# A change to a kernel

A Trainium2 kernel in raw Bass for eight cores. Each change is traced through the code before it is run; then its result is given, and at the end why.

## The inputs

From the reference program:

~~~python
kernel_name = 'mk_recurrent_d1_jaxref_1024_9c03bb'
def setup_inputs(seed: int = 0):
    np.random.seed(seed)
    _w = jnp.asarray
    def _L0_attn_setup():
        import jax, jax.numpy as jnp
        import numpy as np
        EMBED_DIM = 1024
        NUM_HEADS = 16
        HEAD_DIM = EMBED_DIM // NUM_HEADS
        BATCH = 2
        SEQ = 2048
        key = jax.random.key(seed)
        ks = jax.random.split(key, 9)
        f16 = jnp.float16
        def w(k):
            return (jax.random.normal(k, (EMBED_DIM, EMBED_DIM), dtype=jnp.float32) * 0.02).astype(f16)
        def b(k):
            return (jax.random.normal(k, (EMBED_DIM,), dtype=jnp.float32) * 0.02).astype(f16)
        hidden = (jax.random.normal(ks[0], (BATCH, SEQ, EMBED_DIM), dtype=jnp.float32) * 0.5).astype(f16)
        return {'hidden_states': hidden, 'wq': w(ks[1]), 'bq': b(ks[2]), 'wk': w(ks[3]), 'bk': b(ks[4]), 'wv': w(ks[5]), 'bv': b(ks[6]), 'wo': w(ks[7]), 'bo': b(ks[8])}
    _L0_attn_in = _L0_attn_setup()
    def _L0_ffn_setup():
        import jax, jax.numpy as jnp
        import numpy as np
        R = 64
        key = jax.random.key(seed)
        k1, k2, k3 = jax.random.split(key, 3)
        B, S, D_IN, D_OUT = (8, 4096, 1024, 1024)
        x = jax.random.normal(k1, (B, S, D_IN), dtype=jnp.float32)
        weight = jax.random.normal(k2, (D_OUT, D_IN), dtype=jnp.float32) * (1.0 / np.sqrt(D_IN))
        disha = jax.random.normal(k3, (R, D_OUT), dtype=jnp.float32) * 0.01
        return {'x': x, 'weight': weight, 'disha': disha}
    _L0_ffn_in = _L0_ffn_setup()
    _d = {
        "L0_attn_hidden_states": _L0_attn_in["hidden_states"],
        "L0_attn_wq": _L0_attn_in["wq"],
        "L0_attn_bq": _L0_attn_in["bq"],
        "L0_attn_wk": _L0_attn_in["wk"],
        "L0_attn_bk": _L0_attn_in["bk"],
        "L0_attn_wv": _L0_attn_in["wv"],
        "L0_attn_bv": _L0_attn_in["bv"],
        "L0_attn_wo": _L0_attn_in["wo"],
        "L0_attn_bo": _L0_attn_in["bo"],
        "L0_ffn_weight": _L0_ffn_in["weight"],
        "L0_ffn_disha": _L0_ffn_in["disha"],
    }
    _x0 = _d["L0_attn_hidden_states"]
    _d["L0_attn_hidden_states"] = jax.random.normal(jax.random.fold_in(jax.random.key(seed), 1), (8, 2048, 1024), dtype=_x0.dtype)
    del _x0
    return _d
~~~

## The kernel

This version passes the check below. Parts that the changes do not touch are left out, as marked.

~~~python
import numpy as np
import concourse.bass as bass
import concourse.mybir as mybir
from concourse.bass_utils import run_bass_kernel_spmd
from contextlib import ExitStack
F32 = mybir.dt.float32
F16 = mybir.dt.float16
AF = mybir.ActivationFunctionType
ALU = mybir.AluOpType
T, E, H, D = 2048, 1024, 16, 64
NP = 128
NTT = T // NP
ECH = E // NP
NTC = 4
NPAIR = H // 2
QW = 32
NPF = 8
LOG_SET = "natural_log_exp_and_others"
EXP_SET = "exp_and_others"
def fills():
    out = []
    for tc in range(NTC):
        for p in range(NPAIR):
            out += [(tc, p, [(sc, 0, 0)]) for sc in range(4 * tc + 1)]
            out.append((tc, p, [(4 * tc + 1, NP, NP), (4 * tc + 3, 3 * NP, 0)]))
            out.append((tc, p, [(4 * tc + 2, 2 * NP, 2 * NP)]))
    return out
FILLS = fills()
BS = [(f, f + 1) for f in range(0, len(FILLS), 2)]
FIRST = {}
LAST = {}
for _f, (_tc, _p, _units) in enumerate(FILLS):
    FIRST.setdefault((_tc, _p), _f)
    LAST[_tc, _p] = _f
def lowest(f):
    return min(col for _, _, col in FILLS[f][2])
def diagonal(f):
    tc, p, units = FILLS[f]
    cols = [col for sc, off, col in units if sc >= 4 * tc]
    return (min(cols), max(cols) + NP) if cols else None
def kq(tc, *pairs):
    return [(k, tc, p) for p in pairs for k in "KQ"]
GSPLIT = 18
def mix(a, b):
    keyed = [((i + 0.5) / len(a), 0, x) for i, x in enumerate(a)] + [((i + 0.5) / len(b), 1, x) for i, x in enumerate(b)]
    return [x for _, _, x in sorted(keyed, key=lambda y: y[:2])]
def tile_order():
    v = {(c, h): [("V", t, h) for t in range(4 * c, 4 * c + 4)] for c in range(NTC) for h in range(2)}
    g = [("G", t, h) for t in range(NTT) for h in range(2)]
    o = [("O", t, h) for t in range(NTT) for h in range(2)]
    out = v[0, 0] + kq(0, 0)
    out += kq(0, 1, 2) + v[0, 1] + kq(0, 3, 4, 5, 6, 7) + v[1, 0] + kq(1, 0, 1)
    out += kq(1, 2) + mix(kq(1, 3) + v[1, 1] + kq(1, 4, 5, 6, 7), g[0:8]) + v[2, 0] + kq(2, 0, 1)
    out += mix(kq(2, 2, 3) + v[2, 1] + kq(2, 4, 5, 6, 7), g[8:10]) + mix(g[10:GSPLIT] + v[3, 0], []) + kq(3, 0, 1)
    out += mix(kq(3, 2, 3) + v[3, 1] + kq(3, 4), g[GSPLIT:]) + kq(3, 5, 6, 7) + o
    return out
PACE = {0: 20.0, 1: 9.7, 2: 7.6, 3: 5.33}
ADD_BY_POOL = (24, 26, 28)
EARLY = [("V", 2, 0), ("V", 3, 0)]
WINDOW = 4
LANDED = [(0.25, 4.0), (0.33, 4.2), (0.58, 7.2), (0.83, 8.3), (1.33, 9.8), (1.58, 10.6), (2.08, 12.8), (2.33, 13.9), (2.9, 15.7)]
WARM = 12
def chunks(t):
    return ECH + (t[0] == "O" and t[1] >= 12)
class Plan:
    def __init__(self):
        self.tiles = tile_order()
        self.order = {e: [] for e in ("PE", "ACT", "DVE", "POOL", "SP")}
        self.free = dict.fromkeys(self.order, 0.0)
        self.done = {}
# ... lines 71 to 73 left out
        self.before = {}
        self.number = {}
        self.held = [None] * 8
        self.open = []
        self.next_s = self.next_pv = 0
        self.left = list(range(len(self.tiles)))
        self.chunks = 0
        self.quota, due = [], 0.0
        for f, _ in BS:
            self.quota.append(due)
            due += PACE[FILLS[f][0]]
        self.side_work()
        self.walk()
    def job(self, engine, token, us, rank, *after):
        self.waiting[engine].append([rank, len(self.waiting[engine]), token, us, list(after)])
    def side_work(self):
        job = self.job
# ... lines 91 to 107 left out
        for tt in range(NTT):
            if tt >= 12:
                after = kq(3, *range(NPAIR)) + [(k, t, h) for k in "VG" for t in range(12, 16) for h in range(2)]
            elif tt >= 4:
                after = [("ADD", 2 * tt - 8), ("ADD", 2 * tt - 7)]
            else:
                after = [("LNA", 12 + tt)]
            job("SP", ("XR", tt), 0.45, 20, *after)
        for m in range(2 * NTT):
            job("SP", ("STO", m), 0.45, 10, ("ADD", m))
        for tt in range(NTT):
# ... lines 119 to 124 left out
            else:
                job("POOL", ("RSTD", tt), 1.0, 0.5, ("STAT", tt))
            job("DVE", ("LNA", tt), 0.55, -2 if tt < 4 else 19 + tt, ("LNR" if tt < 4 else "RSTD", tt),
                *([("T", tt - 2, 1) if tt - 2 < 4 else ("XT", tt - 2)] if tt >= 2 else []))
            if tt < 4:
                job("ACT", ("EVT", tt, 0), 0.62, 0, ("T", tt, 0))
                job("DVE", ("EVT", tt, 1), 0.45, -1.5, ("T", tt, 1))
        job("ACT", ("SET",), 1.3, 1, ("EVT", 3, 0), ("LNR", 3))
        job("DVE", ("BQ",), 0.2, 0.6, ("CST",), ("LNA", 1))
        job("DVE", ("D2H",), 0.7, 21, ("D2",))
        for i in range(2 * ECH):
            job("DVE", ("WEFF", i), 0.75, 22, ("WL", i), ("D2H",))
        for f in range(len(FILLS)):
            job("ACT", ("E", f), 0.09 + 2 * (512 - lowest(f)) * 0.82e-3, 2 + f * 1e-4, ("S", f),
                *([("PV", f - NPF)] if f >= NPF else [("SET",)]))
            if diagonal(f):
                job("POOL", ("MASK", f), 0.16 + (diagonal(f)[1] - diagonal(f)[0]) * 4.4e-3, f * 1e-4, ("E", f))
        for k in range(32):
            tc, p = k // 8, k % 8
            rank = -1 + k * 1e-3
            job("DVE", ("N1", k), 0.4, rank, ("PV", LAST[tc, p]))
            job("DVE", ("N2", k), 0.8, rank, ("N1", k))
            job("DVE", ("N3", k), 0.7, rank, ("N2", k))
            job("DVE", ("N4", k), 0.72, rank, ("N3", k))
        g_before = []
        for n, t in enumerate(self.tiles):
            kind, i, j = t
            if kind in "KQV":
                if kind in "KQ" and i == 0:
                    job("ACT", ("EV",) + t, 0.66, 1 + n * 1e-3, t, ("BQ",))
                else:
                    job("DVE", ("EV",) + t, 0.75, n * 1e-3, t, *([("BV",)] if kind == "V" else []), *([("LNA", 3)] if kind == "V" and i < 3 and j == 0 else []))
            elif kind == "G":
                job("ACT", ("TH", i, j), 0.64, 1 + n * 1e-3, t, *g_before[-2:-1])
                job("DVE", ("GM", i, j), 0.72, n * 1e-3, ("TH", i, j))
                g_before.append(("GM", i, j))
            else:
                m = 2 * i + j
                if m < 24:
                    job("DVE", ("OM", m), 0.72, n * 1e-3, t, ("BO",), *([("STO", m - 4)] if m >= 4 else [("EV", "Q", 3, 7)]))
                    job("DVE", ("OG", m), 0.72, n * 1e-3, ("OM", m), ("GM", i, j))
                    job("DVE", ("ADD", m), 0.72, n * 1e-3, ("OG", m), ("XR", i))
                else:
                    job("DVE", ("OM", m), 0.72, n * 1e-3, t, ("GM", i, j), ("EV", "Q", 3, 7))
                    if m in ADD_BY_POOL:
                        job("POOL", ("ADD", m), 1.25, 4 + m * 1e-3, ("OM", m), ("XR", i))
                    else:
                        job("DVE", ("ADD", m), 0.72, n * 1e-3, ("OM", m), ("XR", i))
    def ready(self, after):
        t = 0.0
        for a in after:
            if a not in self.done:
                return None
            t = max(t, self.done[a])
        return t
    def pick(self, engine):
        best, first = None, None
        known = []
        for at, w in enumerate(self.waiting[engine]):
            t = self.ready(w[4])
            if t is not None:
# ... lines 186 to 188 left out
        for t, rank, nth, at in known:
            if t <= first + 0.02 and (best is None or (rank, nth) < best[:2]):
                best = (rank, nth, at)
        return (first, best[2]) if best else None
    def tile_needs(self, t, ec):
        kind, i, j = t
        half = ec // 4
        if kind == "V":
            return [("EVT", i, half) if i < 4 else ("XT", i), ("WV", j, half)]
        if kind in "KQ":
            return [("EVT", x, half) if x < 4 else ("XT", x) for x in range(4 * i, 4 * i + 4)] + [("WQK", 8 * i + j)]
        if kind == "G":
            return [("EVT", i, half) if i < 4 else ("XT", i), ("WEFF", 2 * ECH - 1)]
        e = ec - (i >= 12)
        return [("WO",), ("N4", 8 * (i // 4) + e)] if e >= 0 else [("BO",)]
    def pe_choices(self):
        out = []
        now = self.free["PE"]
        def add(rank, what, on, after, slack):
            t = self.ready(after)
            if t is not None:
                out.append((max(now, t + slack), rank, what, on))
        taken = {self.bank[x] for x, _ in self.open}
        n, half = divmod(self.number.get("T", 0), 2)
        if n < 4:
            add(0, "T", (n, half), [("LNA", n), ("CST",)] + ([("EVT", n - 2, half)] if n >= 2 else []), 0.1)
        b = self.next_s
        if b < len(BS):
            after = [("EV", x) + FILLS[f][:2] for f in BS[b] for x in "KQ"]
            early = 0.0
            if b:
                after += [("E", f) for f in BS[b - 1]]
                if all(a in self.done for a in after):
                    early = min(0.225, self.done[after[-1]] - self.done[after[-2]])
            add(1 if self.chunks >= self.quota[b] else 4, "S", b, after, 0.1 - early)
        f = self.next_pv
        if f < len(FILLS):
            tc, p, units = FILLS[f]
            after = [("MASK" if diagonal(f) else "E", f)]
            after += [("EV", "V", sc, p // 4) for sc, _, _ in units]
            if f == FIRST[tc, p] and 8 * tc + p:
                after.append(("N4", 8 * tc + p - 1))
            elif f == 0:
                after += [("EV",) + t for t in EARLY]
            add(2, "PV", f, after, 0.2)
        for n, ec in self.open:
            add(3, "MM", n, self.tile_needs(self.tiles[n], ec), 0.1)
        for place, n in enumerate(self.left[:WINDOW]):
            t = self.tiles[n]
            banks = range(6) if self.next_s == len(BS) else range(2)
            if t in EARLY:
                banks = [6 + EARLY.index(t)]
            for k in banks:
                if k not in taken:
                    after = self.tile_needs(t, 0)
                    if self.held[k] is not None:
                        after.append(self.held[k])
                    if 2 <= k < 6:
                        after.append(("E", len(FILLS) - 1))
                    if t[0] == "G" and t[1] < 13 and t[1] > 0:
                        c = (t[1] - 1) // 4
                        after += [x for x in kq(c, *range(8))] + [(w, t[1] - 1, h) for w in "VG" for h in range(2)]
                    add(3.5 + place * 0.02 + k * 0.002, "NEW", (n, k), after, 0.1)
        return out
    def pe_run(self, start, what, on):
        o = self.order["PE"]
        gap = start - self.free["PE"]
        if o and gap > 0.3 and len(self.bank) < 3:
            o.append(("W", int(gap / 0.24)))
        if what == "T":
            o.append(("T",) + on)
            self.number["T"] = 2 * on[0] + on[1] + 1
            self.free["PE"] = start + 0.23
            self.done[("T",) + on] = start + 0.4
        elif what == "S":
            o.append(("S", on))
            us = 0.11
            for f in BS[on]:
                us += sum(512 - off for _, off, _ in FILLS[f][2]) / 2400
                self.done["S", f] = start + us + 0.15
            self.free["PE"] = start + us + 0.11
            self.next_s += 1
        elif what == "PV":
            o.append(("PV", on))
            _, _, units = FILLS[on]
            us = (sum(512 - off for _, off, _ in units) + (128 if lowest(on) else 256)) / 2400
            self.free["PE"] = start + us
            self.done["PV", on] = start + us + 0.2
            self.next_pv += 1
        else:
            if what == "NEW":
                n, k = on
                self.bank[n] = k
                self.before[n] = self.held[k]
                self.open.append([n, 0])
                self.left.remove(n)
            else:
                n = on
            x = next(x for x in self.open if x[0] == n)
            o.append(("MM", n, x[1]))
            self.free["PE"] = start + 0.2165
            self.chunks += 1
            x[1] += 1
            if x[1] == chunks(self.tiles[n]):
                self.open.remove(x)
                t = self.tiles[n]
                self.done[t] = start + 0.2165 + 0.2
                self.held[self.bank[n]] = {"G": ("GM",) + t[1:], "O": ("OM", 2 * t[1] + t[2])}.get(t[0], ("EV",) + t)
    def walk(self):
        while True:
# ... lines 299 to 307 left out
            if not starts:
                break
            engine = min(starts, key=lambda e: starts[e] if e == "PE" else starts[e][0])
            if engine == "PE":
                c = min((c for c in choices if c[0] <= first + 0.01), key=lambda c: c[1])
                self.pe_run(c[0], c[2], c[3])
                continue
            start, at = starts[engine]
            _, _, token, us, _ = self.waiting[engine].pop(at)
            self.order[engine].append(token)
            if engine == "DVE" and token[0] in ("ADD", "OG", "WEFF"):
                start = self.locked = max(start, self.free["POOL"])
                self.locked += us
            elif engine == "POOL":
                start = max(start, self.locked)
            self.free[engine] = start + us
            if engine == "SP":
                mb = self.sizes[token[0]]
                queued = self.dma_free > start + us
                self.dma_free = max(start + us, self.dma_free) + mb / 0.247
                self.done[token] = self.dma_free + (3.0 if queued else 2.0)
                if token[0] in ("WL", "D2"):
                    self.done[token] += 4.0 if token[0] == "D2" else 1.5
                self.loaded += mb
                if self.loaded < LANDED[-1][0]:
                    self.done[token] = float(np.interp(self.loaded, *zip(*LANDED)))
            else:
                self.done[token] = start + us
        assert not any(self.waiting.values()), {e: w[:3] for e, w in self.waiting.items()}
        assert not self.left and self.next_pv == len(FILLS) and not self.open
def build_program():
    nc = bass.Bass("TRN2", target_bir_lowering=False)
    plan = Plan()
    TILES = plan.tiles
    x_d = nc.dram_tensor("x", [T, E], F16, kind="ExternalInput").ap()
    wqk_d = nc.dram_tensor("wqk", [NPAIR, NP, 2 * ECH * NP], F16, kind="ExternalInput").ap()
    wv_d = nc.dram_tensor("wv", [2, NP, ECH, 512], F16, kind="ExternalInput").ap()
    wo_d = nc.dram_tensor("wo", [NP, ECH, E], F16, kind="ExternalInput").ap()
    wT_d = nc.dram_tensor("wT", [E, E], F32, kind="ExternalInput").ap()
    disha_d = nc.dram_tensor("disha", [64, E], F32, kind="ExternalInput").ap()
    bv_d = nc.dram_tensor("bv", [NP, E], F16, kind="ExternalInput").ap()
    bo_d = nc.dram_tensor("bo", [NP, E], F16, kind="ExternalInput").ap()
    cst_d = nc.dram_tensor("cst", [NP, 2 * NP + 2 * ECH], F16, kind="ExternalInput").ap()
    out_d = nc.dram_tensor("out", [T, E], F32, kind="ExternalOutput").ap()
    base = (nc.sbuf_base + 31) // 32 * 32
    top = nc.sbuf_top
    used = 0
    def at(name, shape, dtype, off=None):
        nonlocal used
        per = int(np.prod(shape[1:])) * mybir.dt.size(dtype)
        if off is None:
            off = used
            used += (per + 31) // 32 * 32
        assert base + off + per <= top, (name, off, per, top - base)
        return nc.alloc_sbuf_tensor_at(name, shape, dtype, offset=base + off)
    KT = at("KT", [NP, ECH, T], F16)
    V = at("V", [NP, NTT, E], F16)
    XG = at("XG", [NP, NTT + 1, ECH, NP], F16)
    o_QA = used
    QA = [at(f"QA{i}", [NP, ECH, 512], F16) for i in range(NTC - 1)]
# ... lines 368 to 375 left out
    PT = at("PT", [NP, NPF, 2, 512], F16)
# ... lines 377 to 381 left out
    R = at("R", [NP, 512], F32)
# ... lines 383 to 402 left out
    def out_buffer(m):
        return xb[m % 4] if m < 24 else xb[4 + m - 24]
    def gate(tt, h):
        if tt < 13:
            return XG[:, tt, 4 * h:4 * h + 4, :].rearrange("p a b -> p (a b)")
        return (xn[0], xn[1], G15)[tt - 13][:, h * 512:(h + 1) * 512]
    def residual(tt):
        return XG[:, tt + 1, :, :].rearrange("p a b -> p (a b)") if tt >= 12 else xin[tt % 4][:]
    def keys(tc, ec):
        return XG[:, 4 * tc + 1:4 * tc + 5, ec, :]
    def nth(engine, kind):
        return {t[1:]: i + 1 for i, t in enumerate(x for x in plan.order[engine] if x[0] == kind)}
# ... lines 415 to 422 left out
    last_use = max(v for (k, i, j), v in n_tile.items() if k in "KQ" and i == 3 or k in "VG" and i >= 12)
# ... lines 424 to 427 left out
    with ExitStack() as ctx:
        e = ctx.enter_context
        PSS = e(nc.psum_tensor("PSS", [NP, 4, 512], F32))
        PSO = e(nc.psum_tensor("PSO", [NP, 512], F32))
        PSR = e(nc.psum_tensor("PSR", [NP, 512], F32))
        PSF = e(nc.psum_tensor("PSF", [NP, 2, 512], F32))
        sem = lambda n: e(nc.semaphore(n))
# ... lines 435 to 449 left out
        s_s, s_exp, s_mask, s_pv = sem("s_s"), sem("s_exp"), sem("s_mask"), sem("s_pv")
# ... lines 451 to 455 left out
        def ps(n):
            b = plan.bank[n]
            return PSF[:, b, :] if b < 2 else PSS[:, b - 2, :] if b < 6 else (PSO, PSR)[b - 6][:]
        psT = [PSS.ap().bitcast(F16)[:, i, 0:512] for i in range(4)]
        def tri(blocks):
            return bass.AP(cst.ap().tensor, cst.ap().offset + NP, [list(cst.ap().ap[0]), [0, 2], [0, blocks], [1, NP]])
        @block.sync
        def sync_program(sp):
            for t in plan.order["SP"]:
# ... lines 465 to 476 left out
                elif t[0] == "WQK":
                    c = t[1]
                    if c >= 3:
                        sp.wait_ge(s_tile, max(n_tile[k, (c - 3) // 8, (c - 3) % 8] for k in "KQ"))
                    sp.dma_start(out=wqk[c % 3][:], in_=wqk_d[c % 8].rearrange(
                        "p (a e o) -> p a e o", a=2, e=ECH)).then_inc(s_wqk[c % 3], 16)
                elif t[0] == "D2":
                    sp.wait_ge(s_tile, n_tile["K", 0, 2])
# ... lines 485 to 491 left out
                        sp.wait_ge(s_tile, n_tile["Q", 0, 2])
# ... lines 493 to 497 left out
                elif t[0] == "WO":
                    sp.wait_ge(s_tile, max(n_tile["G", NTT - 1, h] for h in range(2)))
                    sp.dma_start(out=wo[:], in_=wo_d).then_inc(s_wo, 16)
                elif t[0] == "BO":
                    sp.wait_ge(s_ev["V"], 2 * NTT)
                    sp.dma_start(out=bob[:], in_=bo_d).then_inc(s_bo, 16)
                elif t[0] == "XR":
# ... lines 505 to 511 left out
                    else:
                        sp.wait_ge(s_addv, max(n_add[2 * (tt - 4) + h] for h in range(2)))
                    sp.dma_start(out=xin[tt % 4][:], in_=x_d[tt * NP:(tt + 1) * NP, :]).then_inc(s_x[tt % 4], 16)
                elif t[0] == "STO":
# ... lines 516 to 527 left out
        def tensor_program(pe):
            seen = {}
            def fresh(name, v):
                if seen.get(name, 0) >= v:
                    return False
                seen[name] = v
                return True
            def bank_free(who):
                t = plan.before[who]
                if t is None:
                    return
                if t[0] == "GM":
                    if fresh("gm", n_gm[t[1:]]):
                        pe.wait_ge(s_gm, n_gm[t[1:]])
                elif t[0] == "OM":
                    if fresh("om", n_om[t[1:]]):
                        pe.wait_ge(s_om, n_om[t[1:]])
                else:
                    evicted(*t[1:])
            def evicted(kind, i, j):
                if (kind, i, j) in n_eva:
                    if fresh("eva", n_eva[kind, i, j]):
                        pe.wait_ge(s_eva, n_eva[kind, i, j])
                elif fresh("ev" + kind, n_ev[kind][i, j]):
                    pe.wait_ge(s_ev[kind], n_ev[kind][i, j])
            def tokens(tt, half):
                if tt < 4:
                    if fresh(("evt", half), tt + 1):
                        pe.wait_ge(s_evt[half], tt + 1)
                elif fresh(("xt", tt % 4), 16 * (tt // 4)):
                    pe.wait_ge(s_xt[tt % 4], 16 * (tt // 4))
# ... lines 559 to 565 left out
            for t in plan.order["PE"]:
# ... lines 567 to 578 left out
                elif t[0] == "MM":
                    _, n, ec = t
                    kind, i, j = TILES[n]
                    if ec == 0:
                        bank_free(n)
                        if 2 <= plan.bank[n] < 6 and fresh("exp", len(FILLS)):
                            pe.wait_ge(s_exp, len(FILLS))
                        if kind in "KQ":
                            c = 8 * i + j
# ... lines 588 to 596 left out
                    if ec % 4 == 0 and kind in "VG":
                        tokens(i, ec // 4)
                    if ec % 4 == 0 and kind in "KQ":
                        for tt in range(4 * i, 4 * i + 4):
                            tokens(tt, ec // 4)
                    if kind == "V" and ec % 4 == 0 and fresh(("wv", j, ec), 16):
                        pe.wait_ge(s_wv[j][ec // 4], 16)
                    if kind == "O" and e >= 0 and fresh("nrm", 8 * (i // 4) + e + 1):
                        pe.wait_ge(s_nrm, 8 * (i // 4) + e + 1)
                    if kind == "V":
# ... lines 607 to 611 left out
                    elif kind == "G":
                        l, r = XG[:, i + 1, ec, :], Weff[:, ec, j * 512:(j + 1) * 512]
                    elif e < 0:
                        l, r = part[:], bob[:, j * 512:(j + 1) * 512]
                    else:
                        l, r = QA[i // 4][:, e, i % 4 * NP:(i % 4 + 1) * NP], wo[:, e, j * 512:(j + 1) * 512]
                    for q in range(4):
                        ins = pe.matmul(ps(n)[QW * q:QW * q + QW, :], l[:, QW * q:QW * q + QW], r, start=ec == 0, stop=ec == chunks(TILES[n]) - 1)
                    if ec == chunks(TILES[n]) - 1:
                        ins.then_inc(s_tile, 1)
                elif t[0] == "S":
                    for i, f in enumerate(BS[t[1]]):
                        tc, p, units = FILLS[f]
                        if f == FIRST[tc, p]:
                            evicted("K", tc, p)
                            evicted("Q", tc, p)
                        if f >= 2 and fresh("exp", f - 1):
                            pe.wait_ge(s_exp, f - 1)
                        for sc, off, col in units:
                            for h in range(2):
                                ins = pe.matmul(PSS[:, 2 * i + h, col:col + 512 - off],
                                                KT[64 * h:64 * h + 64, p, sc * NP:(sc + 1) * NP],
                                                QA[tc][64 * h:64 * h + 64, p, off:512], start=True, stop=True)
                        ins.then_inc(s_s, 1)
                elif t[0] == "PV":
                    f = t[1]
                    tc, p, units = FILLS[f]
                    k = 8 * tc + p
                    head, tail = f == FIRST[tc, p], f == LAST[tc, p]
                    if f == 0:
                        for tile in EARLY:
                            evicted(*tile)
                    if head and k > 0 and fresh("nrm", k):
                        pe.wait_ge(s_nrm, k)
                    if diagonal(f):
                        if fresh("mask", n_mask[f,]):
                            pe.wait_ge(s_mask, n_mask[f,])
                    elif fresh("exp", f + 1):
                        pe.wait_ge(s_exp, f + 1)
                    for sc, off, col in units:
                        evicted("V", sc, p // 4)
                        for q in range(4):
                            c = p * NP + D * (q % 2) + QW * (q // 2)
                            pe.matmul(PSO[QW * q:QW * q + QW, off:512], V[:, sc, c:c + QW],
                                      PT[:, f % NPF, q % 2, col:col + 512 - off], start=head, stop=tail)
                    for sc, off, col in units:
                        for q in range(4):
                            tiles = [t for t in ((0, 3), (1, 2))[q // 2] if t >= off // NP]
                            if tiles:
                                a = PT[:, f % NPF, q % 2, :].rearrange("p (t c) -> p t c", c=NP)
                                lo, hi = (t + (col - off) // NP for t in (tiles[0], tiles[-1]))
                                ins = pe.matmul(PSR[QW * q:QW * q + QW, 256 - NP * len(tiles):256], ones[:],
                                                a[:, lo:hi + 1:max(1, hi - lo), :], start=head, stop=tail)
                    ins.then_inc(s_pv, 1)
        @block.vector
        def vector_program(dve):
            for t in plan.order["DVE"]:
                if t[0] == "SA":
                    tt = t[1]
                    dve.wait_ge(s_x[tt % 4], 16 * (tt // 4 + 1))
                    if tt >= 2:
                        dve.wait_ge(s_mv, tt - 1)
                    dve.bn_stats(st6[tt % 2][:, 0:6], xin[tt % 4][:, 0:512]).then_inc(s_st, 1)
                elif t[0] == "STAT":
                    tt = t[1]
# ... lines 677 to 685 left out
                elif t[0] == "LNA":
# ... lines 687 to 696 left out
                    dve.tensor_scalar(xn[tt % 2][:], xin[tt % 4][:], mv[tt % 2][:, 0:1], rstd[tt % 2][:],
                                      ALU.subtract, ALU.mult).then_inc(s_xn, 1)
                elif t[0] == "BQ":
                    dve.wait_ge(s_con, 16)
                    dve.tensor_copy(bqk[:], bqk16).then_inc(s_bqk, 1)
                elif t[0] == "D2H":
                    dve.wait_ge(s_d2, 32)
                    dve.tensor_scalar(D2[:], D2[:], 0.5, None, ALU.mult).then_inc(s_d2h, 1)
                elif t[0] == "WEFF":
                    i, ec, h = t[1], t[1] // 2, t[1] % 2
# ... lines 707 to 709 left out
                    dve.wait_ge(s_wt[h], 16 * (ec + 1))
                    dve.scalar_tensor_tensor(Weff[:, ec, c], wbuf[h][:], 0.5, D2[:, c], ALU.mult, ALU.add).then_inc(s_weff, 1)
                elif t[0] == "EV":
                    _, kind, i, j = t
# ... lines 714 to 717 left out
                    if kind == "V":
                        c = slice(j * 512, (j + 1) * 512)
                        dve.tensor_tensor(V[:, i, c], ps(n), bvb[:, c], ALU.add).then_inc(s_ev["V"], 1)
                    elif kind == "K":
                        dve.tensor_scalar(KT[:, j, i * 512:(i + 1) * 512], ps(n), bqk[:, j:j + 1], None,
                                          ALU.add).then_inc(s_ev["K"], 1)
                    else:
                        if i == 2 and j == 0:
                            dve.wait_ge(s_weff, 2 * ECH)
                        dve.tensor_scalar(QA[i][:, j, :], ps(n), bqk[:, 8 + j:9 + j], None, ALU.add).then_inc(s_ev["Q"], 1)
                elif t[0] == "GM":
                    _, tt, h = t
# ... lines 730 to 733 left out
                    dve.scalar_tensor_tensor(gate(tt, h), th[by_th.index((tt, h)) % 2][:], 1.0, ps(n),
                                             ALU.add, ALU.mult).then_inc(s_gm, 1)
                elif t[0] == "OM":
                    m = t[1]
# ... lines 738 to 744 left out
                    if m < 24:
                        if m == 0:
                            dve.wait_ge(s_bo, 16)
                        dve.tensor_tensor(out_buffer(m)[:], ps(n), bob[:, h * 512:(h + 1) * 512], ALU.add).then_inc(s_om, 1)
                    else:
                        dve.tensor_tensor(out_buffer(m)[:], ps(n), gate(tt, h), ALU.mult).then_inc(s_om, 1)
                elif t[0] == "OG":
                    m = t[1]
                    dve.wait_ge(s_om, n_om[m,])
                    dve.wait_ge(s_gm, n_gm[m // 2, m % 2])
                    dve.tensor_tensor(out_buffer(m)[:], out_buffer(m)[:], gate(m // 2, m % 2), ALU.mult).then_inc(s_og, 1)
                elif t[0] == "ADD":
                    m = t[1]
# ... lines 758 to 764 left out
                    else:
                        dve.wait_ge(s_xl[tt - 12], 16)
                    dve.tensor_tensor(out_buffer(m)[:], out_buffer(m)[:], residual(tt)[:, h * 512:(h + 1) * 512], ALU.add).then_inc(s_addv, 1)
                elif t[0] == "N1":
                    k = t[1]
                    dve.wait_ge(s_pv, LAST[k // 8, k % 8] + 1)
                    if k > 0:
                        dve.wait_ge(s_n2, k)
# ... lines 773 to 784 left out
                elif t[0] == "N3":
# ... lines 786 to 790 left out
                    wide = bass.AP(wide.tensor, wide.offset, [list(wide.ap[0]), [1, 16], [0, QW]])
                    dve.transpose(R[:].rearrange("p (j c) -> p j c", c=QW), wide).then_inc(s_n3, 1)
                elif t[0] == "N4":
                    k = t[1]
                    dve.wait_ge(s_n3, k + 1)
                    dve.tensor_tensor(QA[k // 8][:, k % 8, :], PSO[:], R[:], ALU.mult).then_inc(s_nrm, 1)
        @block.scalar
        def scalar_program(act):
            act.preload_act_table_set(LOG_SET)
            act.wait_ge(s_cst, 1)
            for t in plan.order["ACT"]:
                if t[0] == "LNR":
                    tt = t[1]
                    act.wait_ge(s_mv, tt + 1)
                    if tt >= 2:
                        act.wait_ge(s_xn, tt - 1)
                    act.activation(lnv[tt % 2][:], mv[tt % 2][:, 1:2], AF.Ln, bias=epsc[:]).then_inc(s_ln, 1)
                    act.wait_ge(s_ln, tt + 1)
                    act.activation(rstd[tt % 2][:], lnv[tt % 2][:], AF.Exp, scale=-0.5).then_inc(s_rstd, 1)
                elif t[0] == "SET":
                    act.preload_act_table_set(EXP_SET)
                elif t[0] == "EVT":
                    tt = t[1]
                    act.wait_ge(s_t, 2 * tt + 1)
                    act.activation(XG[:, tt + 1, 0:4, :].rearrange("p a b -> p (a b)"), psT[2 * (tt % 2)], AF.Copy).then_inc(s_evt[0], 1)
                elif t[0] == "E":
                    f = t[1]
                    c = slice(lowest(f), 512)
                    act.wait_ge(s_s, f + 1)
                    if f >= NPF:
                        act.wait_ge(s_pv, f - NPF + 1)
                    act.activation(PT[:, f % NPF, :, c], PSS[:, f % 2 * 2:f % 2 * 2 + 2, c], AF.Exp, bias=-2.0, scale=0.125).then_inc(s_exp, 1)
                elif t[0] == "EV":
                    _, kind, i, j = t
                    n = TILES.index((kind, i, j))
                    if n_eva[kind, i, j] == 1:
                        act.wait_ge(s_bqk, 1)
                    act.wait_ge(s_tile, n_tile[TILES[n]])
                    o = KT[:, j, 0:512] if kind == "K" else QA[0][:, j, :]
                    b = j if kind == "K" else 8 + j
                    act.activation(o, ps(n), AF.Identity, bias=bqk[:, b:b + 1]).then_inc(s_eva, 1)
                elif t[0] == "TH":
                    _, tt, h = t
                    n = TILES.index(("G", tt, h))
                    i = by_th.index((tt, h))
                    act.wait_ge(s_tile, n_tile["G", tt, h])
                    if i >= 2:
                        act.wait_ge(s_gm, i - 1)
                    act.activation(th[i % 2][:], ps(n), AF.Tanh).then_inc(s_th, 1)
        @block.gpsimd
        def gpsimd_program(pool):
            pool.memset(epsc[:], 1e-5).then_inc(s_cst, 1)
            pool.memset(half[:], -0.5)
            pool.memset(part[:], 1.0 / NP)
            pool.memset(ones[:], 1.0).then_inc(s_cst, 1)
            pool.wait_ge(s_cst, 2)
            pool.wait_ge(s_con, 16)
            for t in plan.order["POOL"]:
                if t[0] == "RSTD":
                    tt = t[1]
                    pool.wait_ge(s_mv, tt + 1)
                    pool.wait_ge(s_xn, tt - 1)
                    pool.tensor_tensor(lnv[tt % 2][:], mv[tt % 2][:, 1:2], epsc[:], ALU.add).then_inc(s_ve, 1)
                    pool.wait_ge(s_ve, tt - 3)
                    pool.tensor_tensor(rstd[tt % 2][:], lnv[tt % 2][:], half[:], ALU.pow).then_inc(s_rstdp, 1)
                elif t[0] == "MASK":
                    f = t[1]
                    lo, hi = diagonal(f)
                    pool.wait_ge(s_exp, f + 1)
                    a = PT[:, f % NPF, :, lo:hi].rearrange("p h (b c) -> p h b c", c=NP)
                    pool.tensor_tensor(a, a, tri((hi - lo) // NP), ALU.mult).then_inc(s_mask, 1)
                elif t[0] == "ADD":
                    m = t[1]
                    tt, h = m // 2, m % 2
                    pool.wait_ge(s_om, n_om[m,])
                    pool.wait_ge(s_xl[tt - 12], 16)
                    pool.tensor_tensor(out_buffer(m)[:], out_buffer(m)[:], residual(tt)[:, h * 512:(h + 1) * 512],
                                       ALU.add).then_inc(s_addp, 1)
    return nc
def make_inputs(inputs):
    f16 = np.float16
    x = np.asarray(inputs["L0_attn_hidden_states"])
    wq = np.asarray(inputs["L0_attn_wq"])
# ... lines 874 to 882 left out
    def by_pair(a):
        return a.reshape(NPAIR, NP, ECH, NP).transpose(0, 3, 2, 1)
    def by_row(a):
        return np.ascontiguousarray(a.reshape(E, ECH, NP).transpose(2, 1, 0))
# ... lines 887 to 898 left out
def kernel(**inputs):
    in_maps = make_inputs(inputs)
    nc = build_program()
    res = run_bass_kernel_spmd(nc, in_maps, core_ids=list(range(8)))
    return np.stack([res.results[b]["out"] for b in range(8)], axis=0)
~~~

## The check

Each version is built for the chip and then run in the instruction-level simulator with its race detector on. The run must end, and the outputs must be finite and agree with the reference within bounds. A version can fail by a data race, a semaphore race, a deadlock, NaN or inf, wrong values, a read of memory that it has not written, or a refusal by the build. The simulator fills memory that was never written with NaN and refuses most reads of bytes that still belong to an earlier tile.

## Change 1, to the kernel above

~~~diff
--- before.py
+++ after.py
@@ -21,23 +21,37 @@
     out = []
     for tc in range(NTC):
         for p in range(NPAIR):
-            out += [(tc, p, [(sc, 0, 0)]) for sc in range(4 * tc + 1)]
-            out.append((tc, p, [(4 * tc + 1, NP, NP), (4 * tc + 3, 3 * NP, 0)]))
-            out.append((tc, p, [(4 * tc + 2, 2 * NP, 2 * NP)]))
+            out += [(tc, [(p, sc, 0, 0)]) for sc in range(4 * tc + 1)]
+            out.append((tc, [(p, 4 * tc + 1, NP, NP), (p, 4 * tc + 3, 3 * NP, 0)]))
+            if p % 2 == 0:
+                out.append((tc, [(p, 4 * tc + 2, 2 * NP, 2 * NP), (p + 1, 4 * tc + 2, 2 * NP, 0)]))
     return out
 FILLS = fills()
 BS = [(f, f + 1) for f in range(0, len(FILLS), 2)]
+def pieces():
+    out, left = [], None
+    for f, (tc, units) in enumerate(FILLS):
+        p = units[0][0]
+        out.append((f, tc, p, [u for u in units if u[0] == p]))
+        if left:
+            out.append(left)
+            left = None
+        if units[-1][0] != p:
+            left = (f, tc, p + 1, units[1:])
+    return out
+PIECES = pieces()
 FIRST = {}
 LAST = {}
-for _f, (_tc, _p, _units) in enumerate(FILLS):
-    FIRST.setdefault((_tc, _p), _f)
-    LAST[_tc, _p] = _f
+FREED = {}
+for _n, (_f, _tc, _p, _) in enumerate(PIECES):
+    FIRST.setdefault((_tc, _p), _n)
+    LAST[_tc, _p] = _n
+    FREED[_f] = _n
 def lowest(f):
-    return min(col for _, _, col in FILLS[f][2])
+    return min(col for _, _, _, col in FILLS[f][1])
 def diagonal(f):
-    tc, p, units = FILLS[f]
-    cols = [col for sc, off, col in units if sc >= 4 * tc]
-    return (min(cols), max(cols) + NP) if cols else None
+    tc, units = FILLS[f]
+    return sorted(col // NP for _, sc, _, col in units if sc >= 4 * tc)
 def kq(tc, *pairs):
     return [(k, tc, p) for p in pairs for k in "KQ"]
 GSPLIT = 18
@@ -54,7 +68,7 @@
     out += mix(kq(2, 2, 3) + v[2, 1] + kq(2, 4, 5, 6, 7), g[8:10]) + mix(g[10:GSPLIT] + v[3, 0], []) + kq(3, 0, 1)
     out += mix(kq(3, 2, 3) + v[3, 1] + kq(3, 4), g[GSPLIT:]) + kq(3, 5, 6, 7) + o
     return out
-PACE = {0: 20.0, 1: 9.7, 2: 7.6, 3: 5.33}
+PACE = {0: 24.0, 1: 10.4, 2: 8.0, 3: 5.5}
 ADD_BY_POOL = (24, 26, 28)
 EARLY = [("V", 2, 0), ("V", 3, 0)]
 WINDOW = 4
@@ -136,9 +150,9 @@
             job("DVE", ("WEFF", i), 0.75, 22, ("WL", i), ("D2H",))
         for f in range(len(FILLS)):
             job("ACT", ("E", f), 0.09 + 2 * (512 - lowest(f)) * 0.82e-3, 2 + f * 1e-4, ("S", f),
-                *([("PV", f - NPF)] if f >= NPF else [("SET",)]))
+                *([("PV", FREED[f - NPF])] if f >= NPF else [("SET",)]))
             if diagonal(f):
-                job("POOL", ("MASK", f), 0.16 + (diagonal(f)[1] - diagonal(f)[0]) * 4.4e-3, f * 1e-4, ("E", f))
+                job("POOL", ("MASK", f), 0.16 + len(diagonal(f)) * 0.56, f * 1e-4, ("E", f))
         for k in range(32):
             tc, p = k // 8, k % 8
             rank = -1 + k * 1e-3
@@ -214,23 +228,23 @@
             add(0, "T", (n, half), [("LNA", n), ("CST",)] + ([("EVT", n - 2, half)] if n >= 2 else []), 0.1)
         b = self.next_s
         if b < len(BS):
-            after = [("EV", x) + FILLS[f][:2] for f in BS[b] for x in "KQ"]
+            after = [("EV", x, FILLS[f][0], u[0]) for f in BS[b] for u in FILLS[f][1] for x in "KQ"]
             early = 0.0
             if b:
                 after += [("E", f) for f in BS[b - 1]]
                 if all(a in self.done for a in after):
                     early = min(0.225, self.done[after[-1]] - self.done[after[-2]])
             add(1 if self.chunks >= self.quota[b] else 4, "S", b, after, 0.1 - early)
-        f = self.next_pv
-        if f < len(FILLS):
-            tc, p, units = FILLS[f]
+        n = self.next_pv
+        if n < len(PIECES):
+            f, tc, p, units = PIECES[n]
             after = [("MASK" if diagonal(f) else "E", f)]
-            after += [("EV", "V", sc, p // 4) for sc, _, _ in units]
-            if f == FIRST[tc, p] and 8 * tc + p:
+            after += [("EV", "V", sc, p // 4) for _, sc, _, _ in units]
+            if n == FIRST[tc, p] and 8 * tc + p:
                 after.append(("N4", 8 * tc + p - 1))
-            elif f == 0:
+            elif n == 0:
                 after += [("EV",) + t for t in EARLY]
-            add(2, "PV", f, after, 0.2)
+            add(2, "PV", n, after, 0.2)
         for n, ec in self.open:
             add(3, "MM", n, self.tile_needs(self.tiles[n], ec), 0.1)
         for place, n in enumerate(self.left[:WINDOW]):
@@ -264,14 +278,14 @@
             o.append(("S", on))
             us = 0.11
             for f in BS[on]:
-                us += sum(512 - off for _, off, _ in FILLS[f][2]) / 2400
+                us += sum(512 - off for _, _, off, _ in FILLS[f][1]) / 2400
                 self.done["S", f] = start + us + 0.15
             self.free["PE"] = start + us + 0.11
             self.next_s += 1
         elif what == "PV":
             o.append(("PV", on))
-            _, _, units = FILLS[on]
-            us = (sum(512 - off for _, off, _ in units) + (128 if lowest(on) else 256)) / 2400
+            wide = sum(512 - off for _, _, off, _ in PIECES[on][3])
+            us = 1.5 * wide / 2400
             self.free["PE"] = start + us
             self.done["PV", on] = start + us + 0.2
             self.next_pv += 1
@@ -334,7 +348,7 @@
             else:
                 self.done[token] = start + us
         assert not any(self.waiting.values()), {e: w[:3] for e, w in self.waiting.items()}
-        assert not self.left and self.next_pv == len(FILLS) and not self.open
+        assert not self.left and self.next_pv == len(PIECES) and not self.open
 def build_program():
     nc = bass.Bass("TRN2", target_bir_lowering=False)
     plan = Plan()
@@ -621,24 +635,23 @@
                         ins.then_inc(s_tile, 1)
                 elif t[0] == "S":
                     for i, f in enumerate(BS[t[1]]):
-                        tc, p, units = FILLS[f]
-                        if f == FIRST[tc, p]:
-                            evicted("K", tc, p)
-                            evicted("Q", tc, p)
+                        tc, units = FILLS[f]
+                        for u in units:
+                            evicted("K", tc, u[0])
+                            evicted("Q", tc, u[0])
                         if f >= 2 and fresh("exp", f - 1):
                             pe.wait_ge(s_exp, f - 1)
-                        for sc, off, col in units:
+                        for p, sc, off, col in units:
                             for h in range(2):
                                 ins = pe.matmul(PSS[:, 2 * i + h, col:col + 512 - off],
                                                 KT[64 * h:64 * h + 64, p, sc * NP:(sc + 1) * NP],
                                                 QA[tc][64 * h:64 * h + 64, p, off:512], start=True, stop=True)
                         ins.then_inc(s_s, 1)
                 elif t[0] == "PV":
-                    f = t[1]
-                    tc, p, units = FILLS[f]
+                    f, tc, p, units = PIECES[t[1]]
                     k = 8 * tc + p
-                    head, tail = f == FIRST[tc, p], f == LAST[tc, p]
-                    if f == 0:
+                    head, tail = t[1] == FIRST[tc, p], t[1] == LAST[tc, p]
+                    if t[1] == 0:
                         for tile in EARLY:
                             evicted(*tile)
                     if head and k > 0 and fresh("nrm", k):
@@ -648,20 +661,21 @@
                             pe.wait_ge(s_mask, n_mask[f,])
                     elif fresh("exp", f + 1):
                         pe.wait_ge(s_exp, f + 1)
-                    for sc, off, col in units:
+                    for _, sc, off, col in units:
                         evicted("V", sc, p // 4)
                         for q in range(4):
                             c = p * NP + D * (q % 2) + QW * (q // 2)
                             pe.matmul(PSO[QW * q:QW * q + QW, off:512], V[:, sc, c:c + QW],
-                                      PT[:, f % NPF, q % 2, col:col + 512 - off], start=head, stop=tail)
-                    for sc, off, col in units:
+                                      PT[:, f % NPF, q % 2, col:col + 512 - off], start=head, stop=tail and sc == units[-1][1])
+                    for _, sc, off, col in units:
                         for q in range(4):
                             tiles = [t for t in ((0, 3), (1, 2))[q // 2] if t >= off // NP]
                             if tiles:
                                 a = PT[:, f % NPF, q % 2, :].rearrange("p (t c) -> p t c", c=NP)
                                 lo, hi = (t + (col - off) // NP for t in (tiles[0], tiles[-1]))
                                 ins = pe.matmul(PSR[QW * q:QW * q + QW, 256 - NP * len(tiles):256], ones[:],
-                                                a[:, lo:hi + 1:max(1, hi - lo), :], start=head, stop=tail)
+                                                a[:, lo:hi + 1:max(1, hi - lo), :], start=head,
+                                                stop=tail and (sc == units[-1][1] or len(tiles) == 2))
                     ins.then_inc(s_pv, 1)
         @block.vector
         def vector_program(dve):
@@ -818,7 +832,7 @@
                     c = slice(lowest(f), 512)
                     act.wait_ge(s_s, f + 1)
                     if f >= NPF:
-                        act.wait_ge(s_pv, f - NPF + 1)
+                        act.wait_ge(s_pv, FREED[f - NPF] + 1)
                     act.activation(PT[:, f % NPF, :, c], PSS[:, f % 2 * 2:f % 2 * 2 + 2, c], AF.Exp, bias=-2.0, scale=0.125).then_inc(s_exp, 1)
                 elif t[0] == "EV":
                     _, kind, i, j = t
@@ -855,10 +869,11 @@
                     pool.tensor_tensor(rstd[tt % 2][:], lnv[tt % 2][:], half[:], ALU.pow).then_inc(s_rstdp, 1)
                 elif t[0] == "MASK":
                     f = t[1]
-                    lo, hi = diagonal(f)
+                    blocks = diagonal(f)
                     pool.wait_ge(s_exp, f + 1)
-                    a = PT[:, f % NPF, :, lo:hi].rearrange("p h (b c) -> p h b c", c=NP)
-                    pool.tensor_tensor(a, a, tri((hi - lo) // NP), ALU.mult).then_inc(s_mask, 1)
+                    a = PT[:, f % NPF, :, :].rearrange("p h (b c) -> p h b c", c=NP)
+                    a = a[:, :, blocks[0]:blocks[-1] + 1:max(1, blocks[-1] - blocks[0]), :]
+                    pool.tensor_tensor(a, a, tri(len(blocks)), ALU.mult).then_inc(s_mask, 1)
                 elif t[0] == "ADD":
                     m = t[1]
                     tt, h = m // 2, m % 2
~~~

### Trace

1. Hunks in order.
- `fills()`: tuples become `(tc, [(p, sc, off, col)])`; the 4tc+2 block of an odd pair moves into columns 0:256 of the even pair's fill.
- `pieces()`, `FIRST`, `LAST`, `FREED`: PV work is indexed by piece; this touches `s_pv`.
- `lowest`, `diagonal`: new tuple form; `diagonal` now gives block numbers.
- `PACE`: schedule constants only.
- Plan jobs E, MASK, S, PV: keys and durations.
- PE program, S and PV: PSS, PSO, PSR, PT, KT, QA, stop flags.
- ACT: E's wait on `s_pv`. POOL: MASK slice of PT.

2. Counts. Per tc there are 8(4tc+2)+4 fills: 20, 52, 84, 116, total 272. This is even, so `BS = [(f, f + 1) ...]` never indexes past the end. Pieces are 272+16 = 288. The shared fills are 2, 7, 12, 17; 26, 39, 52, 65; 82, 103, 124, 145; 170, 199, 228, 257.

3. Pieces by hand, tc 0, pairs 0 and 1. Fills: 0 full p0, 1 packed p0, 2 shared p0/p1, 3 full p1, 4 packed p1. Pieces: n0=f0, n1=f1, n2=f2's p0 part, n3=f3, n4=left part of f2, n5=f4. FIRST(0,1)=3, LAST(0,0)=2, LAST(0,1)=5, FREED[2]=4, FREED[3]=3. Can `left` survive the loop's end? The final shared fill 257 is followed by fill 258, which flushes it. Pair order k never goes backwards along the pieces, so PSO and PSR hold one pair at a time.

4. Accumulation. Each head piece is a full fill with sc=0 and off=0, so `start=head` covers PSO[.., 0:512] and PSR[.., 0:256] in all four quadrants. No later piece of the pair has start. That matches the Trainium skill's PSUM page: the first matmul in the group clears the bits, the rest add. For odd pairs the left piece is second, never head. Good.

5. Columns. S on a shared fill writes PSS 256:512 from pair p and 0:256 from p+1; E reads `lowest`=0 to 512, all written. Each matmul has start=True, which clears bits, not data, so the first half stays. Both units of one h go to the same bank from the same row tile (`64 * h`), and h=0 and h=1 use different banks. PV of the left piece: PSO[256:512] takes PT[0:256]. In PSR, off=256, col=0: q//2=0 has tile 3, lo=3-2=1; q//2=1 has tile 2, lo=0; both write columns 128:256, where tiles 3 and 2 live. With col=256, lo is 3 and 2. Correct.

6. Stop flags. The odd tail is packed: sc 4tc+1 (off 128), then 4tc+3 (off 384). PSO stops on the second unit. PSR for q 0,1 has one tile in each unit and stops at the second; q 2,3 has two tiles in the first unit, none in the second, and stops by `len(tiles) == 2`. One stop per quadrant, on the last matmul there. The even tail has one unit and stops at once. The skill says `last_mm` changes nothing in data.

7. Mask. Full diagonal: [0]. Packed: [0, 1]. Shared: columns 256 and 0 give [0, 2]. The slice is 0:3:2, so `a` is [128, 2, 2, 128] with steps 512, 256, 1, and `tri(2)` has the same shape. Is it legal on GpSimd? PT and `cst` are SBUF; three free dims fit the skill's three 3-D patterns of the tensor_tensor layout. Block 2 is the diagonal tile of the even pair (query tile 2, key 4tc+2), and block 0 that of the odd pair. The non-diagonal tiles 3 and 1 are untouched. Right values.

8. Operand readiness. S now waits `evicted("K", tc, u[0])` and Q for each unit, so pair p+1's K and Q are present before fill 2. V is waited per piece with p//4; p and p+1 share the half. N4 writes QA[tc][:, p, :] in place over Q: does it beat S of p? N4 follows N1, which waits `LAST + 1` on `s_pv`; every piece of p follows its E and hence its S. Closed.

9. Ring of 8. E(f) waits `FREED[f - NPF] + 1`. For f=10: FREED[2]=4, `s_pv` >= 5, so both halves of PT slot 2 have been read. N1's `LAST[...] + 1` is in pieces too: 3 for pair 0, 6 for pair 1, matching one `ins.then_inc(s_pv, 1)` per piece. PE completes matmuls in order, so the last `ins` stands for the piece. PV waits for `n_mask[f,]`; the left piece finds it already seen and the mask covered both blocks.

10. Order of E. `s_exp` counts assume E in f order (`pe.wait_ge(s_exp, f + 1)`). FREED is not monotone: FREED[2]=4 but FREED[3]=3. Can the plan put E(11) before E(10) on ACT? E(11) needs only PV 3, E(10) needs PV 4. If ACT sits idle on the ring, PV 3 finishes about 0.16 us earlier, more than the 0.02 tie window in `pick`, and E(11) would be chosen; PE would then take count 11 for E(10). For odd f the swap is blocked, because S of the next pair requires `("E", f) for f in BS[b - 1]`. Exposed are f = 10, 20, 34, 60, 90, 132, 178, 236.

11. Does the ring ever bind there? Let the shared fill be g, with its packed neighbour's E ending at 0. Masks take 1.28 us each, so mask g ends near 2.56; PV g is done near 3.1; N1 to N4 take 2.62, perhaps with up to 0.75 of waiting on DVE; the head PV is done near 6.5 to 7.3 and the left near 6.7 to 7.5. E runs at about 0.93 us each, so E(g+7) ends near 7.4 if ACT is saturated; only then could E(g+8) start. With filler chunks it is later: 5.5 × 0.2165 + 0.55 + 0.7 is about 2.4 us per pair of fills in tc 3, and tc 0 is paced far slower. So when ACT reaches E(g+8) both PV pieces are normally planned and rank (2 + f·1e-4) keeps f first. The margin is thin only if DVE is late while ACT is saturated. `pick` and `walk` are partly left out, so this cannot be fully settled.

12. Deadlock. The plan emits an operation only after its dependencies have a finish time, and the kernel's waits mirror them. Needing K/Q of p+1 earlier delays S but no K/Q tile waits on S in the printed needs; those use PSF banks. EARLY V tiles still precede piece 0. The final assert counts `len(PIECES)`. `after[-1]` and `after[-2]` remain the two E tokens. `__init__`, `side_work`, `sync_program`, `tensor_program` and `vector_program` are partly left out; no unseen line is relied upon.

13. Weighing. Indices, columns, flags and semaphore totals agree. The riskiest new access is the odd half of a shared PT slot, read by the left piece after the next fill's piece; `act.wait_ge(s_pv, FREED[f - NPF] + 1)` protects it from overwriting. The remaining possible fault is a swapped E order giving a race on PT, which the timing estimate makes unlikely. The forecast is a pass.

Verdict before the run: it passes the check (chance of passing: 77 in 100).

### Result

The version failed with a data race.

~~~text
RaceCondition: Single-core race (core 0)
READ(PT_56) without proper synchronization with prior op WRITE(PT_56) which is Activation instruction #298, but this READ is only synchronized with Activation instructions through #297.
Prior Instruction I-11291 : ACT Activation out=[dt.float16@PT_56_set+4096:[[8192, 128], [1, 1024]]] in=[dt.float32@PSS_set:[[2048, 128], [1, 1024]], -2, 0.125, 0] func=ActivationFunctionType.Exp  update:S[s_exp]++1
Current Instruction I-8028 :  PE Matmult out=[dt.float32@PSO_set:[[512, 32], [1, 512]]] in=[dt.float16@PT_56_set+4096:[[8192, 128], [1, 512]], dt.float16@V_44_set+7808:[[16384, 128], [1, 32]]] start_tensor_calc=False stop_tensor_calc=False tile_size=(128, 32) tile_position=(0, 0) 
~~~

## Why change 1 failed

Another version passed the same check. Against the failing version:

~~~diff
--- before.py
+++ after.py
@@ -47,6 +47,8 @@
     FIRST.setdefault((_tc, _p), _n)
     LAST[_tc, _p] = _n
     FREED[_f] = _n
+for _f in range(1, len(FILLS)):
+    FREED[_f] = max(FREED[_f], FREED[_f - 1])
 def lowest(f):
     return min(col for _, _, _, col in FILLS[f][1])
 def diagonal(f):
~~~

`FREED` does not rise with f. Of the 16 shared fills, 228 is the fifteenth: its first piece is 228+14=242, fill 229 is piece 243, and the left piece is 244. So `FREED[228]`=244 but `FREED[229]`=243. The plan's E(237) is therefore ready after PV 243 and E(236) only after PV 244. Both belong to one S pair, so the plan may put E(237) first on ACT.

PE counts: `elif fresh("exp", f + 1)` waits for 237 increments of `s_exp`, and E(0..235) plus E(237) supply them. PV of fill 236 may then read PT before E(236) writes it.

The message fits. `PT_56_set+4096` is slot 4, and `V_44_set+7808` = 7·1024+640 is sc 7, pair 5. Fills 132 and 236 both match. Counting activations from 1 (8 LNR, 4 EVT, 16 EV, 32 TH, 236 E = 296), E(237) is #297 and E(236) is #298, so 236 is likely.

The deciding rule comes from the code: the plain count `f + 1` on `s_exp` names E(f) for every f only if E runs in f order. The repair's `FREED[_f] = max(FREED[_f], FREED[_f - 1])` gives both E jobs the same PV, so the earlier S and lower rank keep f first. That is a cure. A chip could be harmed: the Trainium skill's architecture page calls unsynchronised concurrent access a real hazard, and PE could read fill 228's values (not run).

The trace in hindsight. Step 10 had the fault: "FREED is not monotone", E(11) before E(10), and 236 among the exposed fills. Step 11 then closed it with hand-estimated microseconds: "when ACT reaches E(g+8) both PV pieces are normally planned". That assumed ACT never catches up with the ring at any of the eight places, and nothing printed guarantees it. The printed code points the other way: `pick` takes only jobs with `t <= first + 0.02`, so with ACT idle rank does not hold back an E that is ready more than 0.02 earlier, and the two `FREED` values differ in the wrong direction.

Step 12 is false where it says the waits mirror the plan. The plan depends on `("E", f)` itself, while the kernel waits on a total of `s_exp`, which E(237) can meet. In the first kernel E(f) waited `f - NPF + 1`, which rises with f, so that order was safe. Step 13 rested its pass on the estimate.

To carry over. When a change makes the release point of a ring slot come from a table, check that the table never falls as the index rises wherever a consumer waits on a plain count of the producers. If it falls, do not let a timing estimate stand in for an ordering.
